# Software pipelining of the token-mixer loop across TensorE, ScalarE and VectorE

A Trainium2 kernel in raw Bass, reviewed for correctness before it was run.

## The reference

~~~python
import numpy as np
import jax
import jax.numpy as jnp
def _softmax(x, axis=-1):
    return jax.nn.softmax(x, axis=axis)
def _gelu(x):
    return jax.nn.gelu(x, approximate=True)
def _silu(x):
    return jax.nn.silu(x)
def _sigmoid(x):
    return jax.nn.sigmoid(x)
def _layernorm(x, axis=-1, eps=1e-05):
    m = jnp.mean(x, axis=axis, keepdims=True)
    v = jnp.var(x, axis=axis, keepdims=True)
    return (x - m) / jnp.sqrt(v + eps)
def _scatter_add(tgt, idx, src, axis=0):
    return tgt.at[idx].add(src)
def _segment_sum(src, seg, n):
    return jax.ops.segment_sum(src, seg, n)
kernel_name = 'mk_audio_tower_d1_tok_audfeat512_r4_f85d8a'
def setup_inputs(seed: int=0):
    np.random.seed(seed)
    _w = jnp.asarray
    def _rec_inputs():
        import jax
        import jax.numpy as jnp
        _rk = jax.random.key(seed)
        x = 7.22013e-05 + 1.00017 * jax.random.normal(jax.random.fold_in(_rk, 1), (8, 375, 128), jnp.float32)
        return x
    x = _rec_inputs()
    def _L0_tok_setup():
        import jax, jax.numpy as jnp
        import numpy as np
        B, T, D, H, K = (16, 256, 128, 128, 2)
        key = jax.random.key(seed)
        ks = jax.random.split(key, 7)
        scale = 1.0 / np.sqrt(D * K)
        x = jax.random.normal(ks[0], (B, T, D), dtype=jnp.float32)
        W_z = jax.random.uniform(ks[1], (H, D, K), jnp.float32, -scale, scale)
        b_z = jax.random.uniform(ks[2], (H,), jnp.float32, -scale, scale)
        W_f = jax.random.uniform(ks[3], (H, D, K), jnp.float32, -scale, scale)
        b_f = jax.random.uniform(ks[4], (H,), jnp.float32, -scale, scale)
        W_o = jax.random.uniform(ks[5], (H, D, K), jnp.float32, -scale, scale)
        b_o = jax.random.uniform(ks[6], (H,), jnp.float32, -scale, scale)
        return {'x': x, 'W_z': W_z, 'b_z': b_z, 'W_f': W_f, 'b_f': b_f, 'W_o': W_o, 'b_o': b_o}
    _L0_tok_all = _L0_tok_setup()
    _L0_tok_in = {k: v for k, v in _L0_tok_all.items() if k in ('W_z', 'b_z', 'W_f', 'b_f', 'W_o', 'b_o')}
    del _L0_tok_all
    def _L0_attn_setup():
        import jax, jax.numpy as jnp
        import numpy as np
        NUM_HEADS = 8
        D_MODEL = 128
        HEAD_DIM = D_MODEL // NUM_HEADS
        LN_EPS = 1e-05
        def _rel_shift(x):
            b, h, s, p = x.shape
            x = jnp.pad(x, ((0, 0), (0, 0), (0, 0), (1, 0)))
            x = x.reshape(b, h, p + 1, s)[:, :, 1:, :]
            x = x.reshape(b, h, s, p)
            return x[:, :, :, :s]
        key = jax.random.key(seed)
        ks = jax.random.split(key, 12)
        B, S = (8, 256)
        P = 2 * S - 1
        s = 0.02
        return {'x': jax.random.normal(ks[0], (B, S, D_MODEL), jnp.float32), 'pos_emb': jax.random.normal(ks[1], (P, D_MODEL), jnp.float32), 'ln_w': jnp.ones((D_MODEL,), jnp.float32), 'ln_b': jnp.zeros((D_MODEL,), jnp.float32), 'Wq': jax.random.normal(ks[2], (D_MODEL, D_MODEL), jnp.float32) * s, 'bq': jax.random.normal(ks[3], (D_MODEL,), jnp.float32) * s, 'Wk': jax.random.normal(ks[4], (D_MODEL, D_MODEL), jnp.float32) * s, 'bk': jax.random.normal(ks[5], (D_MODEL,), jnp.float32) * s, 'Wv': jax.random.normal(ks[6], (D_MODEL, D_MODEL), jnp.float32) * s, 'bv': jax.random.normal(ks[7], (D_MODEL,), jnp.float32) * s, 'Wo': jax.random.normal(ks[8], (D_MODEL, D_MODEL), jnp.float32) * s, 'bo': jax.random.normal(ks[9], (D_MODEL,), jnp.float32) * s, 'Wp': jax.random.normal(ks[10], (D_MODEL, D_MODEL), jnp.float32) * s, 'pos_bias_u': jax.random.normal(ks[11], (D_MODEL,), jnp.float32) * s, 'pos_bias_v': jax.random.normal(jax.random.fold_in(key, 99), (D_MODEL,), jnp.float32) * s}
    _L0_attn_all = _L0_attn_setup()
    _L0_attn_in = {k: v for k, v in _L0_attn_all.items() if k in ('pos_emb', 'ln_w', 'ln_b', 'Wq', 'bq', 'Wk', 'bk', 'Wv', 'bv', 'Wo', 'bo', 'Wp', 'pos_bias_u', 'pos_bias_v')}
    del _L0_attn_all
    def _L0_ffn_setup():
        import jax, jax.numpy as jnp
        import numpy as np
        E = 16
        K = 4
        NEG = jnp.float32(-1e+20)
        def _swiglu(x, w1, w2, w3):
            a = x @ w1
            return a * jax.nn.sigmoid(a) * (x @ w2) @ w3
        key = jax.random.key(seed)
        ks = jax.random.split(key, 9)
        B, S, D, H = (32, 128, 128, 1365)
        s = 0.02
        return {'x': jax.random.normal(ks[0], (B, S, D), jnp.float32), 'gate_w': jax.random.normal(ks[1], (D, E), jnp.float32) * s, 'routing_bias': jnp.zeros((E,), jnp.float32), 'w1': jax.random.normal(ks[2], (E, D, H), jnp.float32) * s, 'w2': jax.random.normal(ks[3], (E, D, H), jnp.float32) * s, 'w3': jax.random.normal(ks[4], (E, H, D), jnp.float32) * s, 'sw1': jax.random.normal(ks[5], (D, H), jnp.float32) * s, 'sw2': jax.random.normal(ks[6], (D, H), jnp.float32) * s, 'sw3': jax.random.normal(ks[7], (H, D), jnp.float32) * s}
    _L0_ffn_all = _L0_ffn_setup()
    _L0_ffn_in = {k: v for k, v in _L0_ffn_all.items() if k in ('gate_w', 'routing_bias', 'w1', 'w2', 'w3', 'sw1', 'sw2', 'sw3')}
    del _L0_ffn_all
    return {'x': x, 'L0_tok_W_z': _L0_tok_in['W_z'], 'L0_tok_b_z': _L0_tok_in['b_z'], 'L0_tok_W_f': _L0_tok_in['W_f'], 'L0_tok_b_f': _L0_tok_in['b_f'], 'L0_tok_W_o': _L0_tok_in['W_o'], 'L0_tok_b_o': _L0_tok_in['b_o'], 'L0_attn_pos_emb': _L0_attn_in['pos_emb'], 'L0_attn_ln_w': _L0_attn_in['ln_w'], 'L0_attn_ln_b': _L0_attn_in['ln_b'], 'L0_attn_Wq': _L0_attn_in['Wq'], 'L0_attn_bq': _L0_attn_in['bq'], 'L0_attn_Wk': _L0_attn_in['Wk'], 'L0_attn_bk': _L0_attn_in['bk'], 'L0_attn_Wv': _L0_attn_in['Wv'], 'L0_attn_bv': _L0_attn_in['bv'], 'L0_attn_Wo': _L0_attn_in['Wo'], 'L0_attn_bo': _L0_attn_in['bo'], 'L0_attn_Wp': _L0_attn_in['Wp'], 'L0_attn_pos_bias_u': _L0_attn_in['pos_bias_u'], 'L0_attn_pos_bias_v': _L0_attn_in['pos_bias_v'], 'L0_ffn_gate_w': _L0_ffn_in['gate_w'], 'L0_ffn_routing_bias': _L0_ffn_in['routing_bias'], 'L0_ffn_w1': _L0_ffn_in['w1'], 'L0_ffn_w2': _L0_ffn_in['w2'], 'L0_ffn_w3': _L0_ffn_in['w3'], 'L0_ffn_sw1': _L0_ffn_in['sw1'], 'L0_ffn_sw2': _L0_ffn_in['sw2'], 'L0_ffn_sw3': _L0_ffn_in['sw3']}
def reference(x, L0_tok_W_z, L0_tok_b_z, L0_tok_W_f, L0_tok_b_f, L0_tok_W_o, L0_tok_b_o, L0_attn_pos_emb, L0_attn_ln_w, L0_attn_ln_b, L0_attn_Wq, L0_attn_bq, L0_attn_Wk, L0_attn_bk, L0_attn_Wv, L0_attn_bv, L0_attn_Wo, L0_attn_bo, L0_attn_Wp, L0_attn_pos_bias_u, L0_attn_pos_bias_v, L0_ffn_gate_w, L0_ffn_routing_bias, L0_ffn_w1, L0_ffn_w2, L0_ffn_w3, L0_ffn_sw1, L0_ffn_sw2, L0_ffn_sw3):
    import jax
    import jax.numpy as jnp
    def _L0_tok_ref(x, W_z, b_z, W_f, b_f, W_o, b_o):
        import jax, jax.numpy as jnp
        import numpy as np
        B, T, D, H, K = (16, 256, 128, 128, 2)
        def conv(W, b):
            return jnp.einsum('btd,hd->bth', x[:, :-1, :], W[:, :, 0]) + jnp.einsum('btd,hd->bth', x[:, 1:, :], W[:, :, 1]) + b
        z = jnp.tanh(conv(W_z, b_z))
        f = jax.nn.sigmoid(conv(W_f, b_f))
        o = jax.nn.sigmoid(conv(W_o, b_o))
        def step(c, zfo):
            zt, ft, ot = zfo
            c = ft * c + (1.0 - ft) * zt
            return (c, ot * c)
        c0 = jnp.zeros_like(z[:, 0, :])
        zT = jnp.swapaxes(z, 0, 1)
        fT = jnp.swapaxes(f, 0, 1)
        oT = jnp.swapaxes(o, 0, 1)
        _, h = jax.lax.scan(step, c0, (zT, fT, oT))
        return jnp.swapaxes(h, 0, 1)
    def _L0_attn_ref(x, pos_emb, ln_w, ln_b, Wq, bq, Wk, bk, Wv, bv, Wo, bo, Wp, pos_bias_u, pos_bias_v):
        import jax, jax.numpy as jnp
        import numpy as np
        NUM_HEADS = 8
        D_MODEL = 128
        HEAD_DIM = D_MODEL // NUM_HEADS
        LN_EPS = 1e-05
        def _rel_shift(x):
            b, h, s, p = x.shape
            x = jnp.pad(x, ((0, 0), (0, 0), (0, 0), (1, 0)))
            x = x.reshape(b, h, p + 1, s)[:, :, 1:, :]
            x = x.reshape(b, h, s, p)
            return x[:, :, :, :s]
        B, S, D = x.shape
        H, hd = (NUM_HEADS, HEAD_DIM)
        mu = jnp.mean(x, axis=-1, keepdims=True)
        var = jnp.mean(jnp.square(x - mu), axis=-1, keepdims=True)
        h_ = (x - mu) * jax.lax.rsqrt(var + LN_EPS) * ln_w + ln_b
        q = (h_ @ Wq.T + bq).reshape(B, S, H, hd).transpose(0, 2, 1, 3)
        k = (h_ @ Wk.T + bk).reshape(B, S, H, hd).transpose(0, 2, 1, 3)
        v = (h_ @ Wv.T + bv).reshape(B, S, H, hd).transpose(0, 2, 1, 3)
        bias_u = pos_bias_u.reshape(1, H, 1, hd)
        bias_v = pos_bias_v.reshape(1, H, 1, hd)
        content = jnp.einsum('bhqd,bhkd->bhqk', q + bias_u, k)
        p = (pos_emb @ Wp.T).reshape(-1, H, hd).transpose(1, 0, 2)
        pos_score = jnp.einsum('bhqd,hpd->bhqp', q + bias_v, p)
        pos_score = _rel_shift(pos_score)
        scale = 1.0 / np.sqrt(hd).astype(np.float32)
        attn = jax.nn.softmax((content + pos_score) * scale, axis=-1)
        out = jnp.einsum('bhqk,bhkd->bhqd', attn, v)
        out = out.transpose(0, 2, 1, 3).reshape(B, S, D)
        out = out @ Wo.T + bo
        return x + out
    def _L0_ffn_ref(x, gate_w, routing_bias, w1, w2, w3, sw1, sw2, sw3):
        import jax, jax.numpy as jnp
        import numpy as np
        E = 16
        K = 4
        NEG = jnp.float32(-1e+20)
        def _swiglu(x, w1, w2, w3):
            a = x @ w1
            return a * jax.nn.sigmoid(a) * (x @ w2) @ w3
        gate_out = x @ gate_w + routing_bias
        top_v, top_i = jax.lax.top_k(gate_out, K)
        chosen = jax.nn.one_hot(top_i, E, dtype=x.dtype).sum(axis=-2)
        masked = jnp.where(chosen > 0, gate_out, NEG)
        probs = jax.nn.softmax(masked, axis=-1)
        weights = probs * chosen
        out = _swiglu(x, sw1, sw2, sw3)
        for e in range(E):
            out = out + _swiglu(x, w1[e], w2[e], w3[e]) * weights[..., e:e + 1]
        return out
    h = _L0_tok_ref(x, L0_tok_W_z, L0_tok_b_z, L0_tok_W_f, L0_tok_b_f, L0_tok_W_o, L0_tok_b_o)
    h = h + _L0_attn_ref(_layernorm(h, axis=-1), L0_attn_pos_emb, L0_attn_ln_w, L0_attn_ln_b, L0_attn_Wq, L0_attn_bq, L0_attn_Wk, L0_attn_bk, L0_attn_Wv, L0_attn_bv, L0_attn_Wo, L0_attn_bo, L0_attn_Wp, L0_attn_pos_bias_u, L0_attn_pos_bias_v)
    h = h + _L0_ffn_ref(_layernorm(h, axis=-1), L0_ffn_gate_w, L0_ffn_routing_bias, L0_ffn_w1, L0_ffn_w2, L0_ffn_w3, L0_ffn_sw1, L0_ffn_sw2, L0_ffn_sw3)
    return h
_drawn_inputs = setup_inputs
def setup_inputs(seed=0):
    import zlib
    import numpy as np
    out = dict(_drawn_inputs(seed))
    spreads = {'L0_attn_ln_w': (1.0, 0.6), 'L0_attn_ln_b': (0.0, 0.8), 'L0_ffn_routing_bias': (0.0, 0.8)}
    factors = {'L0_tok_b_f': 3.529,
     'L0_tok_b_o': 3.396,
     'L0_attn_pos_emb': 8.0,
     'L0_attn_Wq': 8.0,
     'L0_attn_bq': 8.0,
     'L0_attn_Wk': 8.0,
     'L0_attn_bk': 8.0,
     'L0_attn_Wv': 6.774,
     'L0_attn_bv': 8.0,
     'L0_attn_Wo': 6.556,
     'L0_attn_bo': 2.882,
     'L0_attn_Wp': 8.0,
     'L0_attn_pos_bias_u': 8.0,
     'L0_attn_pos_bias_v': 8.0,
     'L0_ffn_gate_w': 7.886,
     'L0_ffn_w1': 6.72,
     'L0_ffn_w2': 6.691,
     'L0_ffn_w3': 6.685,
     'L0_ffn_sw1': 3.376,
     'L0_ffn_sw2': 3.367,
     'L0_ffn_sw3': 3.359}
    for name, (base, spread) in spreads.items():
        noise = np.random.default_rng([zlib.crc32(name.encode()), seed]).standard_normal(out[name].shape)
        drawn = base * np.exp(spread * noise) if base else spread * noise
        out[name] = jnp.asarray(drawn.astype(out[name].dtype))
    for name, factor in factors.items():
        out[name] = (out[name] * factor).astype(out[name].dtype)
    return out
~~~

## The kernel before

This version passed the check below.

Parts that the change does not touch are left out, as marked.

~~~python
from contextlib import ExitStack
import numpy as np
import concourse.bass as bass
from concourse import mybir
F32 = mybir.dt.float32
F32R = mybir.dt.float32r
I32 = mybir.dt.int32
U32 = mybir.dt.uint32
ALU = mybir.AluOpType
ACT = mybir.ActivationFunctionType
AX = mybir.AxisListType
P = 128
B = 8
T_IN = 375
T = T_IN - 1
NT = 3
TP = NT * P
T_LAST = T - (NT - 1) * P
X_LAST = T_IN - (NT - 1) * P
D = 128
NH = 8
HD = D // NH
NPAIR = NH // 2
NPOS = 511
POSW = NPOS + 1
E = 16
TOPK = 4
F = 1365
FC = (F + P - 1) // P
F_LAST = F - (FC - 1) * P
EPS = 1e-5
UNITS = NH * NT
NTILES = B * NT
GT = 2 * P
ROUTED = (B * T * TOPK + E * (GT - 1)) // GT
ROUTED += ROUTED % 2
SHARED = NTILES * P // GT
READ, LOW = 4, 1
PAIRS = (FC + 1) // 2
ROW = D + 16
AT_W, AT_E, AT_ID = D, D + TOPK, D + 2 * TOPK
REGION = -(-(B * T + GT) // GT) * GT
ZERO_ROW = E * REGION
DUMP_ROW = ZERO_ROW + GT
XG_ROWS = DUMP_ROW + NT * P * TOPK
F_PAD = -(-F // 8) * 8
# ... lines 47 to 54 left out
class Steps:
# ... lines 56 to 62 left out
    def enter(self, i, per_turn):
        self.outer = self.base + self.n
        self.base, self.n = self.outer + i * per_turn, 0
    def leave(self, turns, per_turn):
        assert self.n == per_turn, (self.n, per_turn)
        self.base, self.n = self.outer + turns * per_turn, 0
# ... lines 69 to 73 left out
POS_TWICE = (10, 13, 16, 19)
POS_AT = {s: [s - 4 + sum(s > t for t in POS_TWICE) + i for i in range(2 if s in POS_TWICE else 1)] for s in range(4, 24)}
# ... lines 76 to 84 left out
J_NEXT, J_PREV = len(side_jobs(False, True)), len(side_jobs(True, False))
J_FULL = J_NEXT + J_PREV
LOOP = B - 3
# ... lines 88 to 93 left out
def build(nc, a, out):
    ctx = ExitStack()
    with ctx:
        address = {}
        def sb(name, shape, dt=F32):
            address[name] = -(-nc.sbuf_base // 32) * 32
            return ctx.enter_context(nc.sbuf_tensor(name, shape, dt))
        def sem(name):
            return ctx.enter_context(nc.semaphore(name))
        bank = [ctx.enter_context(nc.psum_tensor(f"bank{i}", [P, 512], F32)) for i in range(8)]
        pos_dram = nc.dram_tensor("pos_scores", (NH, TP * POSW), F32).ap()
        xg_dram = nc.dram_tensor("dispatched_x", (XG_ROWS, ROW), F32).ap()
        xs_dram = nc.dram_tensor("shared_x", (NTILES * P, D), F32).ap()
        sum_dram = nc.dram_tensor("token_sums", (NTILES * P + GT, D), F32).ap()
# ... lines 108 to 145 left out
        HX = sb("HX", [P, B, TP])
# ... lines 147 to 248 left out
        var_ready, rstd_ready = sem("var_ready"), sem("rstd_ready")
        n2_ready, n2_ps, hn_ready = sem("n2_ready"), sem("n2_ps"), sem("hn_ready")
        hx_ready, hx_done = sem("hx_ready"), sem("hx_done")
        misc_ps, misc_free = sem("misc_ps"), sem("misc_free")
# ... lines 253 to 284 left out
        N_SMALL = 3 + 5 + 2 + 9 + 4
        @block.sync
        def _(sp):
# ... lines 288 to 308 left out
            load_x(0)
            with sp.Fori(1, B) as b:
                load_x(b)
            def write_pos(b, h):
# ... lines 313 to 340 left out
            sp_body(0, True, False, True)
            with sp.Fori(1, 1 + LOOP) as b:
                sp_body(b, True, True, True)
            sp_body(B - 2, True, True, True)
# ... lines 345 to 386 left out
            sp.dma_start(xg_dram[ZERO_ROW:ZERO_ROW + GT, :].rearrange("(t p) d -> p t d", p=P), pad_rows[:, :, :]).then_inc(pads_written, 16)
            with sp.Fori(1, SHARED // 2 - 1) as i:
                for s in range(2):
                    load_shared_x(2 * i + s + 2, s)
                    store_y(2 * i + s - 1, 1 - s)
            sp.wait_ge(pads_written, 16 * (E + 1))
            for j in range(SHARED - 2, SHARED + 2):
                load_routed_weights(j - SHARED + 3, (j + 1) % 2)
                load_routed_x(j + 2 - SHARED, j % 2)
                if j <= SHARED:
                    store_y(j - 1, (j - 1) % 2)
            with sp.Fori(1, ROUTED // 2 - 1) as i:
                for s in range(2):
                    load_routed_weights(2 * i + s + 3, 1 - s)
# ... lines 401 to 406 left out
        def _(pool):
# ... lines 408 to 473 left out
            PER = 2
            with pool.Fori(0, B) as b:
                step.enter(b, PER)
                pool_mixer(b)
            step.leave(B, PER)
            def diag(b, h):
                pw(av_done, NH * (b - 1) + h + 1)
                g.tensor_copy(v_diag[:, :, h, h * HD:(h + 1) * HD], v_rows[:, :, h * HD:(h + 1) * HD]).then_inc(v_diag_ready, 1)
            def copy_hn(b):
                pw(misc_ps, jobs_before(b - 2) + 3) if not isinstance(b, int) or b >= 1 else None
                pw(hn_ready, b + 1)
                g.tensor_copy(hnb[:, :], hnT[:, bass.ds(b * TP, TP)]).then_inc(hnb_ready, 1)
            def split_low(w, s, piece):
# ... lines 487 to 521 left out
                for h in heads[3:]:
                    diag(b + 1, h)
            PER = 1
            copy_hn(0)
            pool_body(-1, False, False, True)
            pool_body(0, True, False, True)
            with pool.Fori(1, 1 + LOOP) as b:
                step.enter(b - 1, PER)
                pool_body(b, True, True, True)
            step.leave(LOOP, PER)
            pool_body(B - 2, True, True, True)
            pool_body(B - 1, True, True, False)
            pool_body(B, False, True, False)
            def add_rows(r, s):
                pw(y_rows_ready, SHARED + r + 1)
                pw(y_added, 32 * r)
                for t in range(2):
                    pool.indirect_dma_start(sum_dram[:, :], bass.IndirectOffsetOnAxis(row_id[:, s, t:t + 1], 0),
                                            y_rows[:, s, t, :], None, compute_op=ALU.add).then_inc(y_added, 16)
            def pool_tile(r, s, split, add):
                for piece in (2, 3):
                    if split:
                        split_low(r + 2, s, piece)
                if split:
                    split_low(r + 2, s, 4)
                if add:
                    add_rows(r - 1, 1 - s)
                if split:
                    split_low(r + 2, s, 5)
            for piece in range(2, 6):
                split_low(1, 1, piece)
            pool_tile(0, 0, True, False)
            pw(y_stored, 16 * SHARED)
            pw(zeroed, 16)
            pool_tile(1, 1, True, True)
            with pool.Fori(1, ROUTED // 2 - 1) as i:
                for s in range(2):
                    pool_tile(2 * i + s, s, True, True)
            pool_tile(ROUTED - 2, 0, True, True)
            pool_tile(ROUTED - 1, 1, False, True)
            add_rows(ROUTED - 1, 1)
        @block.tensor
        def _(pe):
            mm, tr = nc.tensor.matmul, nc.tensor.transpose
            pe.wait_ge(weights_in, 16 * N_SMALL)
            pe.wait_ge(consts_ready, 1)
            raws = [gate_raw[:, i, :].rearrange("h (d k) -> h k d", k=2)[:, k, :] for i in range(3) for k in range(2)]
            raws += [att_raw[:, i, :] for i in range(5)]
            for n, raw in enumerate(raws):
                ins = tr(bank[n // 4][:, (n % 4) * P:(n % 4 + 1) * P], raw, ident[:])
                if n % 4 == 3 or n == len(raws) - 1:
                    ins.then_inc(setup_ps, 1)
            for t in range(4):
                rows = P if t < 3 else NPOS - 3 * P
                ins = tr(bank[3][:, t * P:t * P + rows], pos_raw[0:rows, t, :], ident[0:rows, 0:rows])
            ins.then_inc(setup_ps, 1)
            pe.wait_ge(setup_sb, 5)
            mm(bank[4][:, :], wT[:, 10, :], posT[:, :], start=True, stop=True).then_inc(setup_ps, 1)
            pe.wait_ge(split_ready, 1)
            for j in range(NPAIR):
                wait(pe, setup_sb, 5 + j)
                mm(bank[5][:, :], spread_k_hi[:, j, :], hi_k[:, :], start=True, stop=False)
                mm(bank[5][:, :], spread_k_lo[:, j, :], lo_k[:, :], start=False, stop=True).then_inc(setup_ps, 1)
            def pe_mixer(b):
                pe.wait_ge(x_loaded, 32 * b + 32)
                for t in range(NT):
                    rows = P if t < NT - 1 else X_LAST
                    ins = tr(bank[0][:, t * P:t * P + rows], x_in[0:rows, t, :], ident[0:rows, 0:rows])
                ins.then_inc(xT_ps, 1)
                pe.wait_ge(xT_sb, b + 1)
                for i in range(3):
                    mm(bank[1 + i][:, 0:T], wT[:, 2 * i, :], xT[:, 0:T], start=True, stop=False)
                    mm(bank[1 + i][:, 0:T], wT[:, 2 * i + 1, :], xT[:, 1:T_IN], start=False, stop=True).then_inc(conv_ps, 1)
                pe.wait_ge(hT_ready, b + 1)
                for t in range(NT):
                    ins = tr(bank[4][:, t * P:(t + 1) * P], hT[:, t * P:(t + 1) * P], ident[:])
                ins.then_inc(h_ps, 1)
                pe.wait_ge(n2_ready, b + 1)
                for t in range(NT):
                    ins = tr(bank[5][:, t * P:(t + 1) * P], n2[:, t, :], ident[:])
                ins.then_inc(n2_ps, 1)
            pe.wait_ge(setup_sb, 9)
            with pe.Fori(0, B) as b:
                pe_mixer(b)
            pe.wait_ge(hn_ready, B)
            mi = bank[7]
            def side(b, pos_in_list, name, j):
                index = jobs_before(b) + pos_in_list
                wait(pe, misc_free, index)
                if name == "q":
                    pe.wait_ge(hnb_ready, b + 2)
                    ins = mm(mi[:, 0:TP], wT[:, 6, :], hnb[:, :], start=True, stop=True)
                elif name == "k":
                    ins = mm(mi[:, 0:TP], wT[:, 7, :], hnb[:, :], start=True, stop=True)
                elif name == "v":
                    for t in range(NT):
                        ins = mm(mi[:, t * P:(t + 1) * P], hnb[:, t * P:(t + 1) * P], wT[:, 8, :], start=True, stop=True)
                elif name in ("sqv", "squ", "sk"):
                    hi, lo, sh, sl = {"sqv": (hi_qv, lo_qv, spread_q_hi, spread_q_lo),
                                      "squ": (hi_qu, lo_qu, spread_q_hi, spread_q_lo),
                                      "sk": (hi_k, lo_k, spread_k_hi, spread_k_lo)}[name]
                    if j == 0:
                        pe.wait_ge(split_ready, 3 * b + {"sqv": 5, "squ": 6, "sk": 7}[name])
                    mm(mi[:, 0:TP], sh[:, j, :], hi[:, 0:TP], start=True, stop=False)
                    ins = mm(mi[:, 0:TP], sl[:, j, :], lo[:, 0:TP], start=False, stop=True)
                elif name == "rt":
                    pe.wait_ge(inv_ready, b)
                    for t in range(NT):
                        ins = tr(mi[0:NH, t * P:(t + 1) * P], inv_rowsum[:].rearrange("p (h t) -> p t h", t=NT)[:, t, :], ident[:])
                elif name == "rb":
                    ins = mm(mi[:, 0:TP], head_rows[:, :], inv_T[:, :], start=True, stop=True)
                elif name == "wo":
                    for t in range(NT):
                        ins = mm(mi[:, t * P:(t + 1) * P], oT[:, t * P:(t + 1) * P], wT[:, 9, :], start=True, stop=True)
                elif name == "x2t":
                    pe.wait_ge(x2_ready, b)
                    for t in range(NT):
                        ins = tr(mi[:, t * P:(t + 1) * P], x2[:, t, :], ident[:])
                elif name == "gate":
                    for t in range(NT):
                        ins = mm(mi[:, t * E:(t + 1) * E], x2T[:, t * P:(t + 1) * P], gate_w[:, :], start=True, stop=True)
                elif name == "count":
                    pe.wait_ge(chosen_ready, b)
                    flat = chosen[:, :, :].rearrange("p t e -> p (t e)")
                    mm(mi[:, 0:NT * E], tri[:, :], flat, start=True, stop=True)
                    ins = mm(mi[:, NT * E:2 * NT * E], ones[:, :], flat, start=True, stop=True)
                ins.then_inc(misc_ps, 1)
            def pe_body(b, att, prev, nxt):
                jobs = side_jobs(prev, nxt)
                where = {(name, j): i for i, (_, name, j) in enumerate(jobs)}
                started = not (isinstance(b, int) and b <= 0)
                for s in range(UNITS + 2):
                    u = UNITS * b + s
                    for i, (at, name, j) in enumerate(jobs):
                        if at == s:
                            side(b, i, name, j)
                    if (att and s < UNITS - 1) or (nxt and s == UNITS - 1):
                        h, t = (s + 1) // NT % NH, (s + 1) % NT
                        pair, half = h // 2, 64 * (h % 2)
                        wait(pe, scored, u)
                        if h % 2 == 0 and t == 0 and s == UNITS - 1:
                            pe.wait_ge(misc_free, jobs_before(b) + where["squ", 0] + 1)
                        elif pair == NPAIR - 1 and h % 2 == 0 and t == 0:
                            pe.wait_ge(misc_free, jobs_before(b))
                        mm(bank[(s + 1) % 2][:, 0:T], qu_stack[half:half + 64, pair, t * P:(t + 1) * P],
                           k_stack[half:half + 64, pair, 0:T], start=True, stop=True).then_inc(content_ps, 1)
                    if nxt:
# ... lines 669 to 695 left out
            pe_body(0, True, False, True)
            with pe.Fori(1, 1 + LOOP) as b:
                pe_body(b, True, True, True)
            pe_body(B - 2, True, True, True)
# ... lines 700 to 743 left out
                wait(pe, x_ready, j + 1)
                for c in range(PAIRS):
                    if w is not None and c == 0:
                        pe.wait_ge(w1_lo_ready, 2 * w + 2)
                    wait(pe, silu_ready, PAIRS * j + c - 1)
                    up(s, c, 0, hi1[ws], lo1[ws], a_ps)
                    if w is not None and c == 0:
                        pe.wait_ge(w23_lo_ready, 4 * w + 2)
                    wait(pe, product_ready, PAIRS * j + c - 1)
                    up(s, c, 2, hi2[ws], lo2[ws], b_ps)
                    if c >= 2:
                        down(j, s, ws, w, c - 2)
                    elif not first:
                        down(j - 1, 1 - s, prev_ws, None, PAIRS - 2 + c)
                    if c == 1 and after is not None:
                        transposes(j + 1, 1 - s, after)
                    if c == 3 and not first:
                        y_transposes(j - 1, 1 - s)
            pe.wait_ge(scored, UNITS * B)
            pe.wait_ge(pos_sb, UNITS * B)
            pe.wait_ge(probsT_sb, UNITS * B)
            pe.wait_ge(oT_copied, B)
            pe.wait_ge(misc_free, jobs_before(B))
            transposes(0, 0, 1)
            tile(0, 0, 0, 0, 0, 1)
            tile(1, 1, 0, None, 0, 2)
            with pe.Fori(1, SHARED // 2) as i:
                for s in range(2):
                    tile(2 * i + s, s, 0, None, 0, i + 1 + s)
            tile(SHARED, 0, 1, 1, 0, SHARED // 2 + 1)
            tile(SHARED + 1, 1, 0, 2, 1, SHARED // 2 + 2)
            HALF = (SHARED + ROUTED) // 2
            with pe.Fori(SHARED // 2 + 1, HALF - 1) as i:
                for s in range(2):
                    tile(2 * i + s, s, 1 - s, 2 * i + s - SHARED + 1, s, i + 1 + s)
            tile(2 * HALF - 2, 0, 1, ROUTED - 1, 0, HALF)
            tile(2 * HALF - 1, 1, 0, ROUTED, 1, None)
            down(2 * HALF - 1, 1, 0, None, PAIRS - 2)
            down(2 * HALF - 1, 1, 0, None, PAIRS - 1)
            y_transposes(2 * HALF - 1, 1)
        @block.scalar
        def _(act):
            f = nc.scalar.activation
            step = Steps(act, act_step)
            pe_ready = setup_ps
            for n in range(3):
                act.wait_ge(pe_ready, n + 1)
                w = 4 if n < 2 else 3
                nc.scalar.copy(wT[:, 4 * n:4 * n + w, :].rearrange("p a b -> p (a b)"), bank[n][:, 0:w * P]).then_inc(setup_sb, 1)
            act.wait_ge(pe_ready, 4)
            act.wait_ge(consts_ready, 1)
            nc.scalar.copy(posT[:, 0:NPOS], bank[3][:, 0:NPOS]).then_inc(setup_sb, 1)
            act.wait_ge(weights_in, 16 * N_SMALL)
            step.did(nc.scalar.mul(qbias[:, :], cols[:, 5:7], -0.25))
            step.did(nc.scalar.mul(fz[:, 0:1], cols[:, 3:4], -0.25))
            step.settle()
            f(qbias[:, :], qbias[:, :], ACT.Identity, bias=fz[:, 0:1]).then_inc(setup_sb, 1)
            act.wait_ge(pe_ready, 5)
            nc.scalar.copy(hi_k[:, :], bank[4][:, :])
            nc.scalar.copy(t_k[:, :], bank[4][:, :]).then_inc(t_ready, 1)
            for j in range(NPAIR):
                act.wait_ge(pe_ready, 6 + j)
                nc.scalar.copy(p_stack[:, j, :], bank[5][:, :]).then_inc(setup_sb, 1)
            def act_mixer(b):
                act.wait_ge(xT_ps, b + 1)
                nc.scalar.copy(xT[:, 0:T_IN], bank[0][:, 0:T_IN]).then_inc(xT_sb, 1)
                for i, fn in enumerate((ACT.Tanh, ACT.Sigmoid, ACT.Sigmoid)):
                    act.wait_ge(conv_ps, 3 * b + i + 1)
                    if i == 0:
                        wait(act, hT_ready, b)
                    f(gates[:, i, :], bank[1 + i][:, 0:T], fn, bias=cols[:, i:i + 1]).then_inc(conv_sb, 1)
                act.wait_ge(n2_ps, b + 1)
                f(hnT[:, bass.ds(b * TP, TP)], bank[5][:, 0:TP], ACT.Identity, bias=cols[:, 8:9],
                  scale=cols[:, 7:8]).then_inc(hn_ready, 1)
            act_mixer(0)
            with act.Fori(1, B) as b:
                act_mixer(b)
            mi = bank[7]
            def act_side(b, i, name, j):
                n = jobs_before(b) + i
                if name == "q":
                    act.wait_ge(misc_ps, n + 1)
                    wait(act, split_ready, 3 * b + 4)
                    f(hi_qv[:, :], mi[:, 0:TP], ACT.Identity, bias=qbias[:, 1:2], scale=-0.25)
                    f(t_qv[:, :], mi[:, 0:TP], ACT.Identity, bias=qbias[:, 1:2], scale=-0.25).then_inc(t_ready, 1)
                    f(hi_qu[:, :], mi[:, 0:TP], ACT.Identity, bias=qbias[:, 0:1], scale=-0.25)
                    f(t_qu[:, :], mi[:, 0:TP], ACT.Identity, bias=qbias[:, 0:1], scale=-0.25).then_inc(misc_free, 1)
                elif name == "k":
                    act.wait_ge(misc_ps, n + 1)
                    f(hi_k[:, 0:TP], mi[:, 0:TP], ACT.Identity, bias=cols[:, 4:5])
                    f(t_k[:, 0:TP], mi[:, 0:TP], ACT.Identity, bias=cols[:, 4:5]).then_inc(misc_free, 1)
                elif name in ("sqv", "squ", "sk"):
                    act.wait_ge(misc_ps, n + 1)
                    dst = {"sqv": qv_stack, "squ": qu_stack, "sk": k_stack}[name]
                    nc.scalar.copy(dst[:, j, :], mi[:, 0:TP]).then_inc(misc_free, 1)
                elif name == "x2t":
                    act.wait_ge(misc_ps, n + 1)
                    nc.scalar.copy(x2T[:, :], mi[:, 0:TP]).then_inc(misc_free, 1)
            def act_body(b, att, prev, nxt):
                jobs = side_jobs(prev, nxt)
                for s in range(UNITS + 2):
                    u = UNITS * b + s
                    if nxt:
                        for m in POS_AT.get(s - 1, []):
                            h1, t1 = m // NT, m % NT
                            act.wait_ge(pos_ps, UNITS * (b + 1) + m + 1)
                            if t1 == 0:
                                wait(act, pos_written[h1 % 2], 16 * (4 * (b + 1) + h1 // 2))
                            nc.scalar.copy(pos_out[:, h1 % 2, t1, 1:POSW], bank[2 + m % 2][:, 0:NPOS]).then_inc(pos_sb, 1)
                    for i, (at, name, j) in enumerate(jobs):
                        if at == s:
                            act_side(b, i, name, j)
                    if att and s < UNITS:
                        act.wait_ge(scored, u + 1)
                        wait(act, probsT_ps, u - 1)
                        if s == 0:
                            wait(act, inv_ready, b)
                        f(probs[:, s % 2, 0:T], score[:, s % 2, :], ACT.Exp, bias=least[:, s % 2:s % 2 + 1], scale=-1.0,
                          accum_out=rowsum[:, s:s + 1]).then_inc(probs_ready, 1)
                    if s == 3 and prev:
                        act.wait_ge(av_done, NH * b)
                        nc.scalar.copy(oT_raw[:, :], bank[6][:, 0:TP]).then_inc(oT_copied, 1)
                    if s == 16 and prev:
                        act.wait_ge(shift_ready, b)
                        f(exp_v[:, :, :], shifted_v[:, :, :], ACT.Exp).then_inc(exp_ready, 1)
            act_body(-1, False, False, True)
            act_body(0, True, False, True)
            with act.Fori(1, 1 + LOOP) as b:
                act_body(b, True, True, True)
            act_body(B - 2, True, True, True)
            act_body(B - 1, True, True, False)
            act_body(B, False, True, False)
            def split_high(w, s, piece, loads):
                if piece == 0:
                    act.wait_ge(w_loaded[s], 64 * loads)
                raw, hi = ((raw1, hi1), (raw2, hi2), (raw3, hi3))[piece // 2]
                for rows, part in parts_of(piece):
                    ins = nc.scalar.copy(hi[s][0:rows, part], raw[s][0:rows, part])
                ins.then_inc(w_hi_ready, 1)
            def g_high(j, s, c):
# ... lines 884 to 889 left out
                wait(act, b_ps, PAIRS * (j - 1))
                nc.scalar.copy(x_hi[:, s, :], bank[6][:, 0:GT]).then_inc(x_hi_ready, 1)
            def copy_yT(j, s):
                act.wait_ge(down_ps, PAIRS * (j + 1))
                wait(act, yT_ps, j - 1)
                nc.scalar.copy(yT[:, s, :], bank[4 + s][:, 0:GT]).then_inc(y_sb, 1)
            def act_tile(j, s, split, loads, nxt):
                first = isinstance(j, int) and j == 0
                for c in range(PAIRS):
                    rows, w = (P, 2 * GT) if 2 * c + 1 < FC else (F_LAST, GT)
                    act.wait_ge(a_ps, PAIRS * j + c + 1)
                    wait(act, product_ready, PAIRS * j + c - 1)
                    f(act_a[0:rows, c % 2, 0:w], bank[c % 2][0:rows, 0:w], ACT.Silu).then_inc(silu_ready, 1)
                    if c > 0:
                        g_high(j, s, c - 1)
                    elif not first:
                        g_high(j - 1, 1 - s, PAIRS - 1)
                    if c == 2 and not first:
                        copy_yT(j - 1, 1 - s)
                    if c == 2 and nxt:
                        x_high(j + 1, 1 - s)
                    if split is not None:
                        split_high(split, s, c, loads)
            for i in range(2):
                act.wait_ge(pos_written[i], 16 * NH * B // 2)
            for piece in range(6):
                split_high(0, 0, piece, 1)
            x_high(0, 0)
            act_tile(0, 0, None, None, True)
            act_tile(1, 1, None, None, True)
            with act.Fori(1, SHARED // 2 - 1) as i:
                for s in range(2):
                    act_tile(2 * i + s, s, None, None, True)
            act_tile(SHARED - 2, 0, None, None, True)
            act_tile(SHARED - 1, 1, 1, 1, True)
            HALF = (SHARED + ROUTED) // 2
            with act.Fori(SHARED // 2, HALF - 1) as i:
                for s in range(2):
                    act_tile(2 * i + s, s, 2 * i + s - SHARED + 2, i - SHARED // 2 + 2, True)
            act_tile(2 * HALF - 2, 0, ROUTED, ROUTED // 2 + 1, True)
            act_tile(2 * HALF - 1, 1, None, None, False)
            g_high(2 * HALF - 1, 1, PAIRS - 1)
            copy_yT(2 * HALF - 1, 1)
        @block.vector
        def _(dve):
            v = nc.vector
            step = Steps(dve, dve_step)
            def norm_stats(srcs):
                for t, src in enumerate(srcs):
                    step.did(v.bn_stats(stats[:, t, :], src))
                step.settle(dve_gate)
                for t in range(NT):
                    ins = v.bn_aggr(mv[:, t, :], stats[:, t, :])
                    if t == NT - 1:
                        ins.then_inc(var_ready, 1)
            def normalise(dst, srcs, n, sem_):
                dve.wait_ge(rstd_ready, n + 1)
                for t, src in enumerate(srcs):
                    ins = v.tensor_scalar(dst[:, t, :], src, mv[:, t, 0:1], rstd[:, t:t + 1], ALU.subtract, ALU.mult)
                    if sem_ is None:
                        step.did(ins)
                if sem_ is not None:
                    ins.then_inc(sem_, 1)
            def dve_mixer(b):
                dve.wait_ge(conv_sb, 3 * b + 2)
                step.did(v.scalar_tensor_tensor(out=fz[:, :], in0=gates[:, 1, :], scalar=1.0, in1=gates[:, 0, :],
                                                op0=ALU.subtract, op1=ALU.mult))
                step.settle()
                step.did(v.tensor_tensor_scan(cell[:, :], gates[:, 1, :], fz[:, :], 0.0, ALU.mult, ALU.subtract))
                step.settle()
                dve.wait_ge(conv_sb, 3 * b + 3)
                v.tensor_tensor(hT[:, 0:T], cell[:, :], gates[:, 2, :], ALU.mult).then_inc(hT_ready, 1)
                dve.wait_ge(h_ps, b + 1)
                h_rows = [bank[4][:, t * P:(t + 1) * P] for t in range(NT)]
                x1_rows = [x1[:, t, :] for t in range(NT)]
                norm_stats(h_rows)
                normalise(x1, h_rows, 2 * b, None)
                step.settle()
                norm_stats(x1_rows)
                wait(dve, hx_done, b)
                v.tensor_tensor(hx_part[:, :], bank[4][:, 0:TP], x1[:, :, :].rearrange("p t d -> p (t d)"), ALU.add).then_inc(hx_ready, 1)
                wait(dve, n2_ps, b)
                normalise(n2, x1_rows, 2 * b + 1, n2_ready)
            dve.wait_ge(consts_ready, 1)
            dve.wait_ge(setup_sb, 9)
            PER = 2 + 3 + 3 + 3
            with dve.Fori(0, B) as b:
                step.enter(b, PER)
                dve_mixer(b)
            step.leave(B, PER)
            mi = bank[7]
            def dve_side(b, i, name, part):
                n = jobs_before(b) + i
                if name not in ("v", "rt", "rb", "wo", "gate", "count"):
                    return
                if part == 0:
                    dve.wait_ge(misc_ps, n + 1)
                if (name, part) == ("v", 0):
                    wait(dve, v_diag_ready, NH * (b + 1))
                    v.tensor_tensor(v_rows[:, :, :], mi[:, 0:TP].rearrange("p (t d) -> p t d", t=NT),
                                    bv_row[:, :].unsqueeze(1).to_broadcast([P, NT, D]), ALU.add).then_inc(misc_free, 1)
                elif (name, part) == ("rt", 0):
                    v.tensor_copy(inv_T[:, :], mi[0:NH, 0:TP]).then_inc(misc_free, 1)
                elif (name, part) == ("rb", 0):
                    dve.wait_ge(oT_copied, b)
                    v.tensor_tensor(oT[:, :], oT_raw[:, :], mi[:, 0:TP], ALU.mult).then_inc(misc_free, 1)
                elif (name, part) == ("wo", 0):
                    wait(dve, h2_kept, b - 1)
                    wait(dve, x2_stored, 16 * (b - 1))
                    wait(dve, scattered, 16 * NT * TOPK * (b - 1))
                    v.tensor_tensor(h2[:, :, :].rearrange("p t d -> p (t d)"), mi[:, 0:TP],
                                    HX[:, bass.ds(b - 1, 1), :].rearrange("p o d -> p (o d)"), ALU.add).then_inc(misc_free, 1)
                    dve.wait_ge(misc_free, n + 1)
                    norm_stats([h2[:, t, :] for t in range(NT)])
                elif (name, part) == ("wo", 1):
                    normalise(x2, [h2[:, t, :] for t in range(NT)], 2 * B + b - 1, x2_ready)
                elif (name, part) == ("gate", 0):
                    v.tensor_tensor(logits[:, :, :], mi[:, 0:NT * E].rearrange("p (t e) -> p t e", t=NT),
                                    rb_row[:, :].unsqueeze(1).to_broadcast([P, NT, E]), ALU.add).then_inc(misc_free, 1)
                    wait(dve, misc_free, n + 1, dve_gate)
                    for t in range(NT):
                        step.did(v.max(top_v[:, t, :], logits[:, t, :]))
                    step.settle(dve_gate)
                    for t in range(NT):
                        step.did(v.max_index(top_i[:, t, :], top_v[:, t, :], logits[:, t, :]))
                elif (name, part) == ("gate", 1):
                    step.settle()
                    wait(dve, exp_ready, b - 1)
                    v.tensor_tensor(shifted_v[:, :, :], top_v[:, :, 0:TOPK], top_v[:, :, 0:1].to_broadcast([P, NT, TOPK]),
                                    ALU.subtract).then_inc(shift_ready, 1)
                    step.did(v.tensor_copy(top_f[:, :, :], top_i[:, :, 0:TOPK]))
                    step.settle()
                    ranks = top_f[:, :, :].rearrange("p t k -> p (t k)")
                    step.did(v.tensor_tensor(onehot[:, :, :], ranks.unsqueeze(2).to_broadcast([P, NT * TOPK, E]),
                                             iota_e[:, :].unsqueeze(1).to_broadcast([P, NT * TOPK, E]), ALU.is_equal))
                elif (name, part) == ("gate", 2):
                    step.settle()
                    step.did(v.tensor_tensor(onehot[:, :, :], onehot[:, :, :],
                                             valid[:, :].unsqueeze(2).to_broadcast([P, NT * TOPK, E]), ALU.mult))
                    step.settle()
                    v.tensor_reduce(chosen[:, :, :], onehot[:, :, :].rearrange("p (t k) e -> p t e k", t=NT), AX.X,
                                    ALU.add).then_inc(chosen_ready, 1)
                elif (name, part) == ("count", 0):
                    for t in range(NT):
                        step.did(v.tensor_tensor(before[:, t + 1, :], before[:, t, :], mi[:, (NT + t) * E:(NT + t + 1) * E], ALU.add))
                        step.settle()
                    step.did(v.tensor_tensor(place[:, :, :], before[:, 0:NT, :], mi[:, 0:NT * E].rearrange("p (t e) -> p t e", t=NT), ALU.add))
                    step.settle()
                    v.tensor_copy(before[:, 0, :], before[:, NT, :]).then_inc(misc_free, 1)
                elif (name, part) == ("count", 1):
                    dve.wait_ge(misc_free, n + 1)
                    step.did(v.tensor_tensor(place[:, :, :], place[:, :, :], region_e[:, :].unsqueeze(1).to_broadcast([P, NT, E]), ALU.add))
                    step.settle()
# ... lines 1043 to 1090 left out
            dve_body(0, True, False, True)
            with dve.Fori(1, 1 + LOOP) as b:
                step.enter(b - 1, DVE_PER_BATCH)
                dve_body(b, True, True, True)
            step.leave(LOOP, DVE_PER_BATCH)
            dve_body(B - 2, True, True, True)
            dve_body(B - 1, True, True, False)
# ... lines 1098 to 1189 left out
            dve_tile(1, 1, None, False, shared_rows, True)
            with dve.Fori(1, SHARED // 2 - 1) as i:
                for s in range(2):
                    dve_tile(2 * i + s, s, None, False, shared_rows, True)
# ... lines 1194 to 1197 left out
            HALF = (SHARED + ROUTED) // 2
            with dve.Fori(SHARED // 2 + 1, HALF - 1) as i:
                for s in range(2):
                    dve_tile(2 * i + s, s, 2 * i + s - SHARED + 2, True, routed_rows, True)
# ... lines 1202 to 1205 left out
DVE_PER_BATCH = 26
def kernel(**inputs):
    import concourse.bacc as bacc
    from concourse.bass_utils import run_bass_kernel_spmd as run
    nc = bacc.Bacc("TRN2", target_bir_lowering=False, num_devices=1)
    arrays, aps = {}, {}
    for name, value in inputs.items():
# ... lines 1213 to 1215 left out
        aps[short] = nc.dram_tensor(f"in_{short}", v.shape, mybir.dt.from_np(v.dtype), kind="ExternalInput").ap()
    out = nc.dram_tensor("out", (B, T, D), F32, kind="ExternalOutput").ap()
# ... lines 1218 to 1221 left out
~~~

## The change

The mixer ran each batch element as one serial chain: transposes of x, gate convolutions, scan, norms, transpose of the normalised rows. The change splits the chain on each engine into stages and rotates the loops, so that TensorE and ScalarE produce the gates of element b+1 while VectorE is still in the two norms of element b. The first gates and scan are peeled before the loops, and the last norms and transposes after them. Buffers, banks and semaphores stay the same.

~~~diff
--- before.py
+++ after.py
@@ -581,9 +581,9 @@
             for j in range(NPAIR):
                 wait(pe, setup_sb, 5 + j)
                 mm(bank[5][:, :], spread_k_hi[:, j, :], hi_k[:, :], start=True, stop=False)
                 mm(bank[5][:, :], spread_k_lo[:, j, :], lo_k[:, :], start=False, stop=True).then_inc(setup_ps, 1)
-            def pe_mixer(b):
+            def pe_gates(b):
                 pe.wait_ge(x_loaded, 32 * b + 32)
                 for t in range(NT):
                     rows = P if t < NT - 1 else X_LAST
                     ins = tr(bank[0][:, t * P:t * P + rows], x_in[0:rows, t, :], ident[0:rows, 0:rows])
@@ -591,19 +591,27 @@
                 pe.wait_ge(xT_sb, b + 1)
                 for i in range(3):
                     mm(bank[1 + i][:, 0:T], wT[:, 2 * i, :], xT[:, 0:T], start=True, stop=False)
                     mm(bank[1 + i][:, 0:T], wT[:, 2 * i + 1, :], xT[:, 1:T_IN], start=False, stop=True).then_inc(conv_ps, 1)
+            def pe_h(b):
                 pe.wait_ge(hT_ready, b + 1)
                 for t in range(NT):
                     ins = tr(bank[4][:, t * P:(t + 1) * P], hT[:, t * P:(t + 1) * P], ident[:])
                 ins.then_inc(h_ps, 1)
+            def pe_n2(b):
                 pe.wait_ge(n2_ready, b + 1)
                 for t in range(NT):
                     ins = tr(bank[5][:, t * P:(t + 1) * P], n2[:, t, :], ident[:])
                 ins.then_inc(n2_ps, 1)
             pe.wait_ge(setup_sb, 9)
-            with pe.Fori(0, B) as b:
-                pe_mixer(b)
+            pe_gates(0)
+            with pe.Fori(0, B - 1) as b:
+                pe_h(b)
+                pe_gates(b + 1)
+                pe_n2(b)
+            pe_h(B - 1)
+            pe.wait_ge(hn_ready, B - 1)
+            pe_n2(B - 1)
             pe.wait_ge(hn_ready, B)
             mi = bank[7]
             def side(b, pos_in_list, name, j):
                 index = jobs_before(b) + pos_in_list
@@ -803,22 +811,25 @@
             nc.scalar.copy(t_k[:, :], bank[4][:, :]).then_inc(t_ready, 1)
             for j in range(NPAIR):
                 act.wait_ge(pe_ready, 6 + j)
                 nc.scalar.copy(p_stack[:, j, :], bank[5][:, :]).then_inc(setup_sb, 1)
-            def act_mixer(b):
+            def act_gates(b):
                 act.wait_ge(xT_ps, b + 1)
                 nc.scalar.copy(xT[:, 0:T_IN], bank[0][:, 0:T_IN]).then_inc(xT_sb, 1)
                 for i, fn in enumerate((ACT.Tanh, ACT.Sigmoid, ACT.Sigmoid)):
                     act.wait_ge(conv_ps, 3 * b + i + 1)
                     if i == 0:
                         wait(act, hT_ready, b)
                     f(gates[:, i, :], bank[1 + i][:, 0:T], fn, bias=cols[:, i:i + 1]).then_inc(conv_sb, 1)
+            def act_hn(b):
                 act.wait_ge(n2_ps, b + 1)
                 f(hnT[:, bass.ds(b * TP, TP)], bank[5][:, 0:TP], ACT.Identity, bias=cols[:, 8:9],
                   scale=cols[:, 7:8]).then_inc(hn_ready, 1)
-            act_mixer(0)
-            with act.Fori(1, B) as b:
-                act_mixer(b)
+            act_gates(0)
+            with act.Fori(0, B - 1) as b:
+                act_gates(b + 1)
+                act_hn(b)
+            act_hn(B - 1)
             mi = bank[7]
             def act_side(b, i, name, j):
                 n = jobs_before(b) + i
                 if name == "q":
@@ -949,17 +960,18 @@
                     if sem_ is None:
                         step.did(ins)
                 if sem_ is not None:
                     ins.then_inc(sem_, 1)
-            def dve_mixer(b):
+            def dve_scan(b):
                 dve.wait_ge(conv_sb, 3 * b + 2)
                 step.did(v.scalar_tensor_tensor(out=fz[:, :], in0=gates[:, 1, :], scalar=1.0, in1=gates[:, 0, :],
                                                 op0=ALU.subtract, op1=ALU.mult))
                 step.settle()
                 step.did(v.tensor_tensor_scan(cell[:, :], gates[:, 1, :], fz[:, :], 0.0, ALU.mult, ALU.subtract))
                 step.settle()
                 dve.wait_ge(conv_sb, 3 * b + 3)
                 v.tensor_tensor(hT[:, 0:T], cell[:, :], gates[:, 2, :], ALU.mult).then_inc(hT_ready, 1)
+            def dve_norms(b):
                 dve.wait_ge(h_ps, b + 1)
                 h_rows = [bank[4][:, t * P:(t + 1) * P] for t in range(NT)]
                 x1_rows = [x1[:, t, :] for t in range(NT)]
                 norm_stats(h_rows)
@@ -971,13 +983,16 @@
                 wait(dve, n2_ps, b)
                 normalise(n2, x1_rows, 2 * b + 1, n2_ready)
             dve.wait_ge(consts_ready, 1)
             dve.wait_ge(setup_sb, 9)
+            dve_scan(0)
             PER = 2 + 3 + 3 + 3
-            with dve.Fori(0, B) as b:
+            with dve.Fori(0, B - 1) as b:
                 step.enter(b, PER)
-                dve_mixer(b)
-            step.leave(B, PER)
+                dve_norms(b)
+                dve_scan(b + 1)
+            step.leave(B - 1, PER)
+            dve_norms(B - 1)
             mi = bank[7]
             def dve_side(b, i, name, part):
                 n = jobs_before(b) + i
                 if name not in ("v", "rt", "rb", "wo", "gate", "count"):
~~~

## The check

The check is the build for the chip, then a run in the instruction-level simulator with its race detector on. The run must end, and the outputs must be finite and agree with the reference within bounds. The ways it can end:

A. it passes
B. a data race: two accesses to the same memory (SBUF, PSUM or DRAM) that nothing orders, a PSUM bank conflict among them
C. a semaphore race: a wait that different increments can meet, or an increment or clear that is not ordered with a wait and can change what the wait sees
D. deadlock or hang: instructions wait on each other for ever, whether the build finds the cycle, the simulator stops, or the run times out
E. NaN or inf turns up in an output or on the way
F. wrong values: finite, but they differ from the reference by more than the check allows
G. a read of memory that was never written or still holds another tile's data, or an access out of bounds
H. the build refuses the kernel: no space, an operand or instruction that the hardware rules do not allow, or a check of the builder such as low-precision accumulation
I. the chip stops the program with an error

## The review, before the run

**Orders after the change**
- PE runs gates(0), then for b = 0..6 h(b), gates(b+1), n2(b), then h(7), n2(7).
- ACT runs gates(0), then for b = 0..6 gates(b+1), hn(b), then hn(7).
- DVE runs scan(0), then norms(b), scan(b+1), then norms(7). This is the old DVE instruction order with the loop boundary moved.

**bank[5] (least trusted place)**
- `pe_n2(b)` overwrites what `act_hn(b-1)` reads, and `pe_n2` has no direct wait on `hn_ready` inside the loop.
- PE passes `pe_gates(b+1)` first, which waits `xT_sb >= b+2`. That increment comes from the xT copy of `act_gates(b+1)`, which follows `act_hn(b-1)` in ACT order. The old loop relied on the same kind of chain.
- For b = 7 no later gates exist. The added `pe.wait_ge(hn_ready, B - 1)` covers `act_hn(6)`.

**bank[4]**
- Its readers are the statistics, the x1 normalise and the `hx_part` add of norms(b), all issued before the `n2_ready` increment.
- PE waits `n2_ready >= b+1` in `pe_n2(b)`, ahead of `pe_h(b+1)`. Safe.

**Banks 0 to 3**
- gates(b+1) follows `pe.wait_ge(hT_ready, b + 1)` in `pe_h(b)`.
- `hT_ready` b+1 follows DVE's wait on `conv_sb` 3b+3, so ACT has finished bank[0] and banks 1 to 3 of element b. Safe.

**SBUF buffers**
- `xT`: ACT rewrites it in gates(b+1) after waiting `conv_ps` 3b+3 in gates(b).
- `gates`: `wait(act, hT_ready, b)` called with b+1 requires scan(b) complete, including its read of `gates[:, 2, :]`.
- `hT`: scan(b+1) follows norms(b), which waited `h_ps >= b+1`, so PE has finished reading it.
- `n2`: `wait(dve, n2_ps, b)` still guards the rewrite.
- `x1`, `fz`, `cell`, `stats`, `mv`: the DVE order is unchanged.
- `rstd`, `hx_part`: the Pool handshake sees the same DVE sequence per element.
- `fz` as ACT scratch in setup: `dve_scan(0)` stays after `dve.wait_ge(setup_sb, 9)`.
- `x_in`: x(b+1) is still consumed under `x_loaded` 32(b+1)+32 and released by `xT_ps`. The loader body is not shown, but one transpose group per element still releases it.

**Deadlock**
- In trip b, PE in gates(b+1) needs `xT_sb` b+2. ACT reaches that after hn(b-1), which needs only `n2_ps` b from the previous PE trip.
- ACT's gate wait needs scan(b), which DVE issued before norms(b).
- norms(b) needs `h_ps` b+1, already issued by PE ahead of gates(b+1), and `n2_ps` b.
- scan(b+1) needs `conv_sb` 3b+6, which ACT gives before it blocks in hn(b).
- No cycle. The tail closes too: `hn_ready` 7 needs `n2_ps` 7, from the last PE loop trip.

**Semaphores running ahead**
- `n2_ps` cannot reach b+2 before ACT's wait for b+1, since `pe_n2(b+1)` needs `xT_sb` b+3 or, at the end, `hn_ready` 7.
- `hT_ready` cannot reach b+2 before both waiters of b+1: scan(b+1) needs `h_ps` b+1 from PE and the new `conv_sb` counts from ACT.

**Step counts on DVE**
- scan(0) does 2 steps before the loop. One trip does 3 + 3 + 3 in norms plus 2 in scan, which is 11 = `PER`, so the assertion in `leave` holds.
- `enter` takes outer = 2, so bases are 2 + 11b. The total is 2 + 77 + 9 = 88, the same as 8 × 11 before, and later phases start from the same value.

**Loop bounds, indices, numerics**
- gates cover 0..7, and h, n2, hn, scan and norms each cover 0..7 once. `bass.ds(b * TP, TP)` stays within 8 × 384.
- Arithmetic and operand shapes are untouched. ACT functions in the loop are the same set.
- The remaining doubt is hidden storage sharing between mixer buffers whose lifetimes now overlap.

Chances: A 94%, B 2.5%, C 1%, D 1%, E 0.2%, F 0.6%, G 0.3%, H 0.3%, I 0.1%.

Forecast: A

## The result

The version passed the check.

## An earlier try

An earlier version of this change failed with a data race:

~~~text
PsumBankConflict: PSUM bank conflict (core 0): PE WRITE(bank5) and the earlier Activation READ(bank5) both use PSUM bank 5, partitions 0-31, and nothing orders them: the earlier instruction is Activation instruction #52 and engine PE is only synchronized with Activation instructions through #51. Two engines may not access one 2048-byte PSUM bank within the same 32-partition quadrant at the same time, reads included and whether or not their bytes overlap (here partitions 0-127 on Activation and 0-127 on PE): the bank is one single-ported RAM per partition and the hardware does not arbitrate. On trn2 the NEFF runs to completion and NRT reports TRAINIUM_NC_ERROR_TYPE_PSUM_COLLISION (NRT_EXEC_COMPLETED_WITH_ERR, code 1004), a colliding read can return corrupted data and a colliding Activation or DVE write is mostly dropped; measured for every pairing of a PE write, an Activation read or write and a DVE read or write in one block, clean across quadrants and across banks. Order the two with a semaphore wait, or put them on different banks. (neuron-cc's scheduler fences such pairs, in a pass concourse does not run; Tile serializes the accesses to each PSUM bank.)
[cut]
~~~

From that version to this one:

~~~diff
--- before.py
+++ after.py
@@ -603,18 +603,19 @@
                     ins = tr(bank[5][:, t * P:(t + 1) * P], n2[:, t, :], ident[:])
                 ins.then_inc(n2_ps, 1)
             pe.wait_ge(setup_sb, 9)
             pe_gates(0)
             with pe.Fori(0, B - 1) as b:
                 pe_h(b)
                 pe_gates(b + 1)
                 pe_n2(b)
             pe_h(B - 1)
+            pe.wait_ge(hn_ready, B - 1)
             pe_n2(B - 1)
             pe.wait_ge(hn_ready, B)
             mi = bank[7]
             def side(b, pos_in_list, name, j):
                 index = jobs_before(b) + pos_in_list
                 wait(pe, misc_free, index)
                 if name == "q":
                     pe.wait_ge(hnb_ready, b + 2)
                     ins = mm(mi[:, 0:TP], wT[:, 6, :], hnb[:, :], start=True, stop=True)
~~~

## Why

**Bank 5 inside the loop.** `pe_n2(b)` overwrites what `act_hn(b-1)` reads. The PE loop waits for nothing on `hn_ready`; the order comes through the gates.

PE runs `pe_gates(b + 1)` before `pe_n2(b)`, and `pe_gates(b + 1)` waits `xT_sb` for b+2. ACT gives that increment with the xT copy of `act_gates(b+1)`. On ACT that copy follows `act_hn(b-1)`, the last call of the previous trip.

**Bank 5 in the tail.** For b = 7 there is no later gates call. `pe_h(7)` waits `hT_ready` 8, which rests on `scan(7)` and so on `conv_sb` 24, the last sigmoid of `act_gates(7)`. `act_hn(6)` stands directly after that sigmoid on ACT, and no other wait shown before `pe_n2(7)` reaches it.

The line `pe.wait_ge(hn_ready, B - 1)` closes this: seven increments come from hn(0) to hn(6).

The earlier try decides the point. It differs only by that line, and the detector named a PE write and an Activation read on bank 5, with PE synchronised "through #51" and the read at #52.

The count agrees. ACT setup has 13 instructions (3 copies, posT, 2 mul, qbias, hi_k, t_k, 4 p_stack), gates(0) has 4, and each of 7 trips has 5. That makes 52, so #52 is hn(6) and #51 is the last sigmoid of gates(7), if numbering starts at 1 and covers only these.

**Neighbouring slips, not run.**
- A tail wait of `B - 2` would reach only hn(5), which leaves the same race.
- A tail wait of `B` before `pe_n2(B - 1)` would hang: PE would wait for hn(7), which waits for `n2_ps` 8 from the `pe_n2` placed after that wait.
- `act_hn(b)` before `act_gates(b + 1)` would hang. ACT would wait in hn(b) for `n2_ps` b+1, which PE gives only after `pe_gates(b + 1)`. PE would wait there for `xT_sb` b+2, which ACT has not yet given.
- `pe_n2(b)` before `pe_gates(b + 1)` would lose the `xT_sb` chain and bring the bank 5 race into the loop.

**Bank 4.** `pe_h(b+1)` overwrites the rows read by `norms(b)`. PE passes `n2_ready` b+1 in `pe_n2(b)` first, and DVE increments it on the last instruction of `norms(b)`.

**Banks 0 to 3, `gates`, `xT`, `hT`.** `pe_h(b)` waits `hT_ready` b+1, which rests on `conv_sb` 3b+3, so ACT has read banks 0 to 3 before `pe_gates(b + 1)` writes them. `wait(act, hT_ready, b)`, now called with b+1, keeps ACT from rewriting `gates` before scan(b) has finished. ACT rewrites `xT` only after `conv_ps` 3b+3. `dve_scan(b + 1)` writes `hT` after `norms(b)` has waited `h_ps` b+1.

**Step counts.** scan gives 2 steps and `norms` 3 + 3 + 3, so a trip still gives `PER` = 11. With scan(0) ahead and `norms(7)` behind, the total is 2 + 77 + 9 = 88, as before.

**What the evidence does not settle.** The Pool mixer and the x loader are left out, so their part of the handshakes rests on the pass alone. No run shows whether the overlap saves time.

## On a chip

The order on banks 4 and 5 often rests on the semaphore of a later instruction of the same engine, such as the xT copy standing after `act_hn(b-1)`; the detector accepts this. The Trainium skill's page "PSUM — Partial Sum Buffer" calls the ScalarE and VectorE queues strict FIFO and makes two engines' simultaneous access to one bank and quadrant a hardware error that can leave wrong data, but nothing shown runs this kernel on a chip.

## The review in hindsight

The forecast was right. The deciding step was taking bank 5 as the least trusted place and splitting it in two. Inside the loop the wait on `xT_sb` orders the write, and "For b = 7 no later gates exist. The added `pe.wait_ge(hn_ready, B - 1)` covers `act_hn(6)`." The earlier try fails on that bank between those two engines, and its instruction numbers fit that read.

One step is looser than it should be. Bank 4 was closed because its readers are "all issued before the `n2_ready` increment", but what matters is that they have finished. The statistics and the x1 normalise are followed by `step.settle` calls, but for the `hx_part` add the lines shown rest on DVE finishing its instructions in order, which the review did not say.

## What to carry to other kernels

When a loop is rotated to overlap stages, list for each reused PSUM bank the wait that orders its next write after another engine's last access, and note whether that wait sits in another stage. A peeled last trip can drop the stage that carried it, and the tail then needs an order of its own; the earlier try lacked only that one line and raced on bank 5. Count that wait's value against the increments already due by then.
